# A change to a kernel

A Trainium2 kernel in Tile for eight cores. Each change is traced through the code before it is run; then its result is given, and at the end why.

## The inputs

From the reference program:

~~~python
kernel_name = 'mk_conv_preact_d2_conv_nhwc256_f8c1e7'
~~~

The reference program's inputs, by name, type and shape, before any split over the cores:

~~~text
x: bfloat16 [1, 128, 256, 256]
L0_conv_ln_w: bfloat16 [128, 256, 256]
L0_conv_ln_b: bfloat16 [128, 256, 256]
L0_conv_wq: bfloat16 [256, 128]
L0_conv_wk: bfloat16 [256, 128]
L0_conv_wv: bfloat16 [256, 128]
L0_conv_wb: bfloat16 [4, 128]
L0_conv_wg_w: bfloat16 [256, 128]
L0_conv_wg_b: bfloat16 [256]
L0_conv_wrep_w: bfloat16 [128, 256]
L0_conv_wrep_b: bfloat16 [128]
L1_conv_nonbatched_bias: bfloat16 [1, 8, 256, 256]
L1_conv_Wq: bfloat16 [256, 256]
L1_conv_Wk: bfloat16 [256, 256]
L1_conv_Wv: bfloat16 [256, 256]
L1_conv_Wg: bfloat16 [256, 256]
L1_conv_gating_bias: bfloat16 [256]
L1_conv_Wo: bfloat16 [256, 256]
L1_conv_bo: bfloat16 [256]
~~~

## The kernel

This version passes the check below. Parts that the changes do not touch are left out, as marked.

~~~python
import concourse.bass as bass
import concourse.tile as tile
from concourse import mybir
from concourse.libnrt import ArmIdentity
from concourse.masks import make_identity
from concourse.kernels.custom_comms.mesh import (
    tile_mesh_allgather_device,
    tile_mesh_alltoall_device,
)
from concourse.kernels.custom_comms.operand import get_peer_info
dt = mybir.dt
ACT = mybir.ActivationFunctionType
ALU = mybir.AluOpType
AX = mybir.AxisListType
NB_MAX = 48.0
BIAS_MAX = 30.0
REC_MAX = 1e18
REC_MIN = 1e-33
BF, FH, F32, FR = dt.bfloat16, dt.float16, dt.float32, dt.float32r
GROUPS = [list(range(8))]
CORE3 = ("core_a", "core_b", "hbm")
ROWS = 32
CH = 16
def input_shard_spec():
    return {
        "x": (None, None, CORE3, None),
        "L0_conv_ln_w": (None, CORE3, None),
        "L0_conv_ln_b": (None, CORE3, None),
    }
def kernel(tc, ins, outs):
    nc = tc.nc
    out = outs[0]
    PE, DVE, SC, POOL = nc.tensor, nc.vector, nc.scalar, nc.gpsimd
    stage = nc.dram_tensor("gather_stage", [8, CH, 256, 256], BF)
    with tc.sbuf_pool(name="const", bufs=1) as cp:
        id_b = cp.tile([128, 128], BF, name="id_b")
        id_h = cp.tile([128, 128], FH, name="id_h")
        ones_b = cp.tile([128, 128], BF, name="ones_b")
        ones_n = cp.tile([128, 128], BF, name="ones_n")
# ... lines 40 to 43 left out
        shift = cp.tile([128, 1], F32, name="shift")
        DVE.memset(shift[:], -20.0)
        shift1 = cp.tile([128, 1], F32, name="shift1")
        DVE.memset(shift1[:], 20.0)
        w1 = {n: cp.tile([128, 2, 256], BF, name="w1_" + n) for n in ("q", "k", "v", "g", "o")}
        nbT = cp.tile([128, 8, 2, 256], BF, name="nbT")
        gb1 = cp.tile([128, 2], F32, name="gb1")
        bo1 = cp.tile([128, 2], F32, name="bo1")
        bn2 = cp.tile([128, 2, 8, 6], F32, name="bn2")
        recs = cp.tile([128, 2 * ROWS, 4], F32, name="recs")
        lw = cp.tile([128, ROWS, 256], BF, name="lw", tag="A")
        raw1 = cp.tile([128, 13, 2, 256], BF, name="raw1")
        gbr = cp.tile([128, 4], BF, name="gbr")
        blk = cp.tile([128, 128], F32, name="blk")
        blk3 = blk[:].rearrange("p (g e) -> p g e", e=8)
        POOL.memset(blk[:], 1.0 / 64.0)
        POOL.affine_select(out=blk3, in_=blk3, compare_op=ALU.is_ge, fill=0.0, base=0,
                           pattern=[[-8, 16], [0, 8]], channel_multiplier=1)
        POOL.affine_select(out=blk3, in_=blk3, compare_op=ALU.is_ge, fill=0.0, base=7,
                           pattern=[[8, 16], [0, 8]], channel_multiplier=-1)
        Mp = [cp.tile([128, 2, 4, 32], BF, name=f"Mp{a}") for a in range(4)]
        for m in Mp:
            POOL.memset(m[:], 0.0)
        dummy = cp.tile([128, 2], F32, name="dummy")
        rmax = cp.tile([128, 2], F32, name="rmax")
        nbmax = cp.tile([128, 9], F32, name="nbmax")
        doubts = cp.tile([128, 4], F32, name="doubts")
        flag = cp.tile([128, 1], mybir.dt.int32, name="flag")
        ones_f = cp.tile([128, 128], F32, name="ones_f")
# ... lines 73 to 77 left out
        ):
            def bank(shape, dtype=F32, name="m"):
                return ps.tile(shape, dtype, name=name, tag="m", bufs=4)
            def pair_bank(shape, name="S"):
                return ps.tile(shape, F32, name=name, tag="S", bufs=2)
            x = lp.tile([128, ROWS, 256], BF, name="x")
            lb = lp.tile([128, ROWS, 256], BF, name="lb", tag="B")
            with tc.manual_schedule(engines={mybir.EngineType.SP}):
# ... lines 86 to 90 left out
                wqT = lp.tile([128, 256], FH, name="wqT")
                wkT = lp.tile([128, 256], FH, name="wkT")
                wgT = lp.tile([128, 256], FH, name="wgT")
                wvT = lp.tile([128, 256], FH, name="wvT")
                wbT = lp.tile([128, 4], FH, name="wbT")
                wrT = lp.tile([128, 2, 128], BF, name="wrT")
# ... lines 97 to 100 left out
                raw["wr"] = lp.tile([128, 256], BF, name="raw_wr")
                gb0 = lp.tile([128, 2], BF, name="gb0")
                gb0h = lp.tile([128, 2], F32, name="gb0h")
                rb0 = lp.tile([128, 128], BF, name="rb0")
                acc = [bank([128, 512], name=f"acc{a}") for a in range(2)]
                for t in range(16):
                    sq = wp.tile([128, 512], BF, name="sq", bufs=3)
# ... lines 108 to 114 left out
                st = lp.tile([128, 64], F32, name="st")
# ... lines 116 to 122 left out
                stall = lp.tile([128, 8, 64], F32, name="stall", tag="ga")
                tile_mesh_allgather_device(tc, stall[:], st[:], "R p f -> S p R f", replica_groups=GROUPS)
                DVE.tensor_copy(lb[:, 16:24, :8], stall[:, :, :8])
                raw["wb"] = lp.tile([4, 128], BF, name="raw_wb")
# ... lines 127 to 129 left out
                for n in ("wv", "wg_w", "wq", "wk"):
                    raw[n] = lp.tile([128, 2, 128], BF, name="raw_" + n)
# ... lines 132 to 143 left out
            tot = lp.tile([128, 64], F32, name="tot")
            DVE.tensor_reduce(tot[:], stall[:].rearrange("p r f -> p f r"), AX.X, ALU.add)
            mean, ex2 = tot[:, :32], tot[:, 32:]
            var = lp.tile([128, 32], F32, name="var")
            u = lp.tile([128, 32], F32, name="u")
            ratio = lp.tile([128, 32], F32, name="ratio")
            lnv = lp.tile([128, 1], F32, name="lnv")
            ma = lp.tile([128, 32], F32, name="ma")
# ... lines 152 to 155 left out
            DVE.tensor_tensor(ratio[:], ratio[:], var[:], ALU.mult)
            DVE.tensor_reduce(lnv[:], ratio[:], AX.X, ALU.add)
            DVE.tensor_scalar(lnv[:], lnv[:], 1.0 / 32.0, 1e-5, ALU.mult, ALU.add)
            SC.activation(u[:], u[:], ACT.Sqrt, scale=lnv[:])
            SC.activation(dummy[:], u[:, :2], ACT.Exp, scale=0.0)
            sd, u = u, lp.tile([128, 32], F32, name="u2")
            DVE.reciprocal(u[:], sd[:])
            DVE.scalar_tensor_tensor(ma[:], mean, -1.0, u[:], ALU.mult, ALU.mult)
            xl = lp.tile([128, ROWS * 256], FH, name="xl")
            xl3 = xl[:].rearrange("p (r j) -> p r j", j=256)
            vx = lp.tile([128, ROWS, 2, 4, 65], FH, name="vx")
            POOL.memset(vx[:, :, :, :, 64:65], 2.0)
            bloc = lp.tile([128, 2, 4, ROWS], FH, name="bloc")
            pbias = [bank([128, ROWS, 4], name="pbias") for _ in range(2)]
            wrp = lp.tile([128, 4, 64], BF, name="wrp")
            def centre(g):
                js = slice(8 * g, 8 * g + 8)
                if 6 <= g < 22:
                    SC.activation(
                        xl3[:, :, js], x[:, :, js], ACT.Identity, bias=ma[:, g : g + 1], scale=u[:, g : g + 1]
                    )
                else:
                    DVE.tensor_scalar(
                        xl3[:, :, js], x[:, :, js], mean[:, g : g + 1], u[:, g : g + 1], ALU.subtract, ALU.mult
                    )
            def affine(k, op, halves=((0, ROWS),)):
                w, o = ((lw, ALU.mult), (lb, ALU.add))[op]
                js = slice(64 * k, 64 * k + 64)
                for r0, r1 in halves:
                    eng = POOL if k == 3 else DVE
                    eng.tensor_tensor(xl3[:, r0:r1, js], xl3[:, r0:r1, js], w[:, r0:r1, js], o)
                if op == 0:
                    for t in range(4):
                        wb = bank([128, 512], name="warm1")
                        PE.matmul(wb[:], id_h[:], xl3[:, 8 * t : 8 * t + 8, js], start=True, stop=True)
            def weights():
                for n, dst, sc in (("wq", wqT, 0.125), ("wk", wkT, 1.0), ("wv", wvT, 1.0), ("wg_w", wgT, 1.0)):
                    pt = bank([128, 256], BF)
                    for t in range(2):
                        PE.transpose(pt[:, t * 128 : t * 128 + 128], raw[n][:, t], id_b[:])
                    SC.activation(dst[:], pt[:], ACT.Copy, scale=sc)
            def weights_out():
                DVE.tensor_scalar(gb0h[:], gb0[:], 0.5, None, ALU.mult)
                DVE.tensor_copy(wrp[:], raw["wr"][:].rearrange("o (c h) -> o h c", h=4))
                pt = bank([128, 2, 128], BF)
                for t in range(2):
                    PE.transpose(pt[:, t], wrp[:, 2 * t : 2 * t + 2].rearrange("o h c -> o (h c)"), id_b[:])
                DVE.tensor_copy(wrT[:], pt[:])
            def pair_bias(jt):
                for r in range(ROWS):
                    k0 = 256 * r + 128 * jt
                    PE.matmul(pbias[jt][:, r], xl[:, k0 : k0 + 128], wbT[:], start=True, stop=True)
                DVE.tensor_copy(bloc[:, jt], pbias[jt][:].rearrange("p r h -> p h r"))
            def values(r):
                if r % 4 == 0:
                    pv = pair_bank([128, 2, 2, 256], name="pv")
                    pvs = [pv[:, 0], pv[:, 1]]
                else:
                    pvs = [bank([128, 2, 256], name="pv1")[:] for q in range(2)]
                for q in range(2):
                    for jt in range(2):
                        k0 = 256 * (r + q) + 128 * jt
                        PE.matmul(pvs[q][:, jt], xl[:, k0 : k0 + 128], wvT[:], start=True, stop=True)
                if r % 4 == 0:
                    SC.copy(
                        vx[:, r : r + 2, :, :, :64].rearrange("p q t h c -> p (q t) h c"),
                        pv[:].rearrange("p q t (h c) -> p (q t) h c", h=4),
                    )
                else:
                    for q in range(2):
                        DVE.tensor_copy(vx[:, r + q, :, :, :64], pvs[q].rearrange("p t (h c) -> p t h c", h=4))
            EVERY = {
                mybir.EngineType.PE, mybir.EngineType.Activation, mybir.EngineType.DVE, mybir.EngineType.Pool,
            }
            with tc.manual_schedule(engines=EVERY):
                for g in [*range(24, 32), *range(8), *range(22, 24), *range(8, 22)]:
                    centre(g)
                affine(3, 0, ((0, 16), (16, 32)))
                affine(0, 0)
                affine(1, 0)
                affine(3, 1, ((16, 32), (0, 16)))
                affine(0, 1, ((16, 32), (0, 16)))
                affine(2, 0)
                affine(1, 1)
                affine(2, 1)
                pt = bank([128, 4], BF)
                PE.transpose(pt[:], raw["wb"][:], id_b[:4, :4])
                SC.copy(wbT[:], pt[:])
                pair_bias(0)
                weights()
                pair_bias(1)
                ball = lp.tile([128, 8, 256], FH, name="ball", tag="ga")
# ... lines 248 to 250 left out
                for r in range(0, ROWS, 2):
                    values(r)
                    if r == 8:
                        weights_out()
            def prepare(k):
                if k < 5:
                    pt = bank([128, 2, 2, 128], BF)
                    for jt in range(2):
                        for t in range(2):
                            PE.transpose(pt[:, jt, t], raw1[:, 8 + k, t, 128 * jt : 128 * jt + 128], id_b[:])
                    SC.copy(w1["qkvgo"[k]][:], pt[:].rearrange("p j t e -> p j (t e)"))
                elif k < 13:
                    h = k - 5
                    pt = bank([128, 2, 256], BF)
                    for kt in range(2):
                        for t in range(2):
                            PE.transpose(
                                pt[:, kt, 128 * t : 128 * t + 128], raw1[:, h, t, 128 * kt : 128 * kt + 128], id_b[:]
                            )
                    if h % 4:
                        SC.activation(nbT[:, h], pt[:], ACT.Exp)
                    else:
                        SC.copy(nbT[:, h], pt[:])
            top = lp.tile([128, 2], F32, name="top")
# ... lines 275 to 280 left out
            biasT = lp.tile([128, 2, 256], FH, name="biasT")
            biasE = lp.tile([128, 4, 2, 256], BF, name="biasE")
            def expand(h):
                src = ball[:].rearrange("p R (t h r) -> p h t R r", t=2, h=4)[:, h]
                if h == 0:
                    DVE.tensor_copy(biasT[:].rearrange("p t (R r) -> p t R r", R=8), src)
                else:
                    SC.activation(biasE[:, h].rearrange("p t (R r) -> p t R r", R=8), src, ACT.Exp)
            x1 = cp.tile([128, 2, 8, 2, CH, 16], FH, name="x1", tag="A")
            N0 = 2 * ROWS
            qs, ks, gts, Ps, os_, ogs = {}, {}, {}, {}, {}, {}
            qk = lp.tile([128, 2, 2, 2, 512], FR, name="qk", tag="B")
            Xs = []
            def swap(h):
                if h == 0:
                    Xs.append(cp.tile([128, 2, 8, 2, CH, 16], FH, name="X", tag="X"))
                X = Xs[0]
                tile_mesh_alltoall_device(
                    tc,
                    X[:, h].rearrange("p s j c i -> p s (j c i)"),
                    x1[:, h].rearrange("p s j c i -> p s (j c i)"),
                    replica_groups=GROUPS,
                )
            def gate(rr, g):
                if g == 0:
                    gts[rr] = wp.tile([128, 2, 512], FH, name="gT", bufs=6)
                pg = bank([128, 512], name="pg")
                PE.matmul(
                    pg[:], wgT[:, 128 * g : 128 * g + 128], xl[:, 512 * rr : 512 * rr + 512], start=True, stop=True
                )
                SC.activation(gts[rr][:, g], pg[:], ACT.Tanh, bias=gb0h[:, g : g + 1], scale=0.5)
            def project(rr, part):
                if part == 0:
                    qs[rr] = qk[:, 0, rr % 2]
                    ks[rr] = qk[:, 1, rr % 2]
                g = part // 2
                w, dst = ((wqT, qs[rr]), (wkT, ks[rr]))[part % 2]
                pq = bank([128, 512], name="pq")
                PE.matmul(
                    pq[:], w[:, 128 * g : 128 * g + 128], xl[:, 512 * rr : 512 * rr + 512], start=True, stop=True
                )
                if part % 2:
                    SC.copy(dst[:, g], pq[:])
                else:
                    DVE.tensor_copy(dst[:, g], pq[:])
            def scores(u):
                r, g = u // 2, u % 2
                qT, kT, c0 = qs[r // 2], ks[r // 2], 256 * (r % 2)
                S = pair_bank([128, 2, 2, 256])
                if g == 0:
                    PE.matmul(S[:, 0], id_h[:], biasT[:], start=True, stop=False)
                for kt in range(2):
                    for b in range(2):
                        pp = slice(64 * b, 64 * b + 64)
                        PE.matmul(
                            S[:, b, kt],
                            kT[pp, g, c0 + 128 * kt : c0 + 128 * kt + 128],
                            qT[pp, g, c0 : c0 + 256],
                            start=b + g > 0,
                            stop=b + g > 0 or kt == 1,
                        )
                Ps[u] = wp.tile([128, 2, 2, 256], BF, name="P", bufs=4)
                SC.activation(Ps[u][:], S[:], ACT.Exp, bias=shift[:])
            def scale(u):
                POOL.tensor_tensor(Ps[u][:, 1], Ps[u][:, 1], biasE[:, 2 * (u % 2) + 1], ALU.mult)
                if u % 2 == 1:
                    DVE.tensor_tensor(Ps[u][:, 0], Ps[u][:, 0], biasE[:, 2], ALU.mult)
            def average(u):
                r, g = u // 2, u % 2
                P = Ps.pop(u)
                if g == 0:
                    os_[r] = wp.tile([128, 2, 4, 64], FH, name="o")
                O = bank([128, 2, 2, 65], name="O")
                for qt in range(2):
                    for b in range(2):
                        for kt in range(2):
                            PE.matmul(
                                O[:, qt, b],
                                P[:, b, kt, 128 * qt : 128 * qt + 128],
                                vx[:, r, kt, 2 * g + b],
                                start=kt == 0,
                                stop=kt == 1,
                            )
                rec = recs[:, u].rearrange("p (t b) -> p t b", t=2)
                DVE.reciprocal(rec, O[:, :, :, 64])
                return O
            def divide(u, O):
                r, g = u // 2, u % 2
                rec = recs[:, u].rearrange("p (t b) -> p t b", t=2)
                DVE.tensor_tensor(
                    os_[r][:, :, 2 * g : 2 * g + 2],
                    O[:, :, :, :64],
                    rec.unsqueeze(3).to_broadcast([128, 2, 2, 64]),
                    ALU.mult,
                )
            def turn(r):
                o = os_.pop(r)
                oT = bank([128, 2, 256], FH, name="oT")
                for g in range(2):
                    for qt in range(2):
                        PE.transpose(
                            oT[:, g, 128 * qt : 128 * qt + 128],
                            o[:, qt, 2 * g : 2 * g + 2].rearrange("p h c -> p (h c)"),
                            id_h[:],
                        )
                ogs[r] = wp.tile([128, 2, 256], FH, name="og")
                DVE.scalar_tensor_tensor(
                    ogs[r][:], gts[r // 2][:, :, 256 * (r % 2) : 256 * (r % 2) + 256], 1.0, oT[:], ALU.add, ALU.mult
                )
# ... lines 390 to 406 left out
            ALL = {
                mybir.EngineType.PE, mybir.EngineType.Activation, mybir.EngineType.DVE, mybir.EngineType.Pool,
            }
            with tc.manual_schedule(engines=ALL):
                for part in range(4):
                    project(0, part)
                for rr in range(2):
                    for g in range(2):
                        gate(rr, g)
# ... lines 416 to 421 left out
                for u in range(N0 + 4):
                    if u + 1 < N0:
                        scores(u + 1)
                    if 0 <= u - 1 < N0:
                        O = average(u - 1)
                    if u // 4 + 1 < ROWS // 2:
                        project(u // 4 + 1, u % 4)
                    if u % 2 == 0 and u // 4 + 2 < ROWS // 2:
                        gate(u // 4 + 2, u % 4 // 2)
                    if 0 <= u - 1 < N0:
                        divide(u - 1, O)
                    if u % 2 == 1 and 0 <= u // 2 - 1 < ROWS:
                        turn(u // 2 - 1)
                    if u % 2 == 0 and 0 <= u // 2 - 2 < ROWS:
                        finish_row(u // 2 - 2)
                        if u // 2 - 2 == 15:
# ... lines 438 to 455 left out
        ):
            def bank(shape, dtype=F32, name="m"):
                return ps.tile(shape, dtype, name=name, tag="m", bufs=4)
            mvx = lp.tile([128, 5], F32, name="mvx")
            mv = mvx[:, :4].rearrange("p (a b) -> p a b", a=2)
            DVE.tensor_reduce(mvx[:, 4:5], doubts[:, 1:4], AX.X, ALU.add)
            tmp = lp.tile([128, 2], F32, name="tmp")
# ... lines 463 to 466 left out
            mva = lp.tile([128, 8, 5], F32, name="mva")
# ... lines 468 to 471 left out
            X = Xs[0]
            for h in range(8):
                DVE.tensor_reduce(
                    nbmax[:, h : h + 1],
                    raw1[:, h].rearrange("p t k -> p (t k)"),
                    AX.X,
                    ALU.max,
                    apply_absolute_value=True,
                )
            ms = lp.tile([128, 5], F32, name="ms")
            DVE.tensor_reduce(ms[:], mva[:].rearrange("p r f -> p f r"), AX.X, ALU.add)
            pst = bank([128, 2, 2])
            PE.matmul(pst[:].rearrange("p a b -> p (a b)"), blk[:], ms[:, :4], start=True, stop=True)
            gs = lp.tile([128, 2, 2], F32, name="gs")
            DVE.tensor_copy(gs[:], pst[:])
            rj = lp.tile([128, 2], F32, name="rj")
# ... lines 488 to 493 left out
            SC.activation(rj[:], rj[:], ACT.Sqrt)
            SC.activation(dummy[:], rj[:], ACT.Exp, scale=0.0)
            sd, rj = rj, lp.tile([128, 2], F32, name="rj2")
            DVE.reciprocal(rj[:], sd[:])
            pf = bank([128, 1], name="pf")
            DVE.tensor_reduce(nbmax[:, 8:9], nbmax[:, :8], AX.X, ALU.max)
            DVE.tensor_scalar(doubts[:, 0:1], nbmax[:, 8:9], NB_MAX, None, ALU.is_gt)
            DVE.tensor_tensor(doubts[:, 0:1], doubts[:, 0:1], ms[:, 4:5], ALU.add)
            PE.matmul(pf[:], ones_f[:], doubts[:, 0:1], start=True, stop=True)
            DVE.tensor_scalar(flag[:], pf[:], 0.0, None, ALU.is_gt)
            V = lp.tile([128, CH, 2, 8, 33], FH, name="V")
            POOL.memset(V[:, :, :, :, 32:33], 2.0)
            xn = lp.tile([128, 2, CH, 256], FH, name="xn")
            def normalise(c0, c1):
                for jt in range(2):
                    for h in range(2):
                        DVE.tensor_scalar(
                            xn[:, jt, c0:c1].rearrange("p c (s h i) -> p h s c i", s=8, h=2)[:, h],
                            X[:, h, :, jt, c0:c1],
                            gs[:, jt, 0:1],
                            rj[:, jt : jt + 1],
                            ALU.subtract,
                            ALU.mult,
                        )
            widen = lp.tile([128, 2, 128], FH, name="widen")
            offset = lp.tile([128, 2, 128], F32, name="offset")
            row = lp.tile([128, 256], F32, name="row")
            def residual():
                for jt in range(2):
                    POOL.tensor_scalar(widen[:, jt], id_h[:], sd[:, jt : jt + 1], None, ALU.mult)
                    POOL.tensor_scalar(
                        offset[:, jt], ones_f[:], gs[:, jt, 0:1], bo1[:, jt : jt + 1], ALU.mult, ALU.add
                    )
                    POOL.tensor_tensor(ident[:, jt], ones_f[:], id_h[:], ALU.mult)
            def residual_row():
                pr = bank([128, 256], name="pr")
                for jt in range(2):
                    PE.matmul(
                        pr[:, 128 * jt : 128 * jt + 128], offset[:, jt], ident[:, jt], start=True, stop=True
                    )
                SC.copy(row[:], pr[:])
            ident = lp.tile([128, 2, 128], F32, name="ident")
            with tc.collective(replica_groups=GROUPS, shared_outs=[stage[:]], sems=8, alternate_barrier_sems=True) as cc:
# ... lines 537 to 539 left out
                def arms():
                    for arm in tc.SwitchCoreId([mybir.EngineType.Pool], n=128):
                        rank = arm.logical % 8
                        yield arm, rank, arm.logical - rank
# ... lines 544 to 575 left out
                def where(n):
                    return n // 4, (n // 2) % 2, n % 2
                def project(c2, part):
                    if part == 0:
                        qs[c2] = wp.tile([128, 2, 2, 256], FH, name="qT1", bufs=3)
                        ks[c2] = wp.tile([128, 2, 2, 256], FH, name="kT1", bufs=3)
                        gs_[c2] = wp.tile([128, 2, 2, 256], FH, name="gT1", bufs=3)
                    if part < 6:
                        n, dst = (("q", qs[c2]), ("k", ks[c2]), ("g", gs_[c2]))[part // 2]
                        e = part % 2
                        pq = bank([128, 512], name="pq")
                        for jt in range(2):
                            PE.matmul(
                                pq[:],
                                w1[n][:, jt, 128 * e : 128 * e + 128],
                                xn[:, jt, 2 * c2 : 2 * c2 + 2].rearrange("p c i -> p (c i)"),
                                start=jt == 0,
                                stop=jt == 1,
                            )
                        d = dst[:, e].rearrange("p c i -> p (c i)")
                        if n == "q":
                            SC.activation(d, pq[:], ACT.Copy, scale=32.0**-0.5)
                        elif n == "k":
                            SC.copy(d, pq[:])
                        else:
                            SC.activation(d, pq[:], ACT.Tanh, bias=gb1[:, e : e + 1], scale=0.5)
                    else:
                        c = 2 * c2 + part - 6
                        pv = bank([128, 2, 256], name="pv")
                        for it in range(2):
                            for jt in range(2):
                                PE.matmul(
                                    pv[:, it],
                                    xn[:, jt, c, 128 * it : 128 * it + 128],
                                    w1["v"][:, jt],
                                    start=jt == 0,
                                    stop=jt == 1,
                                )
                        SC.copy(V[:, c, :, :, :32], pv[:].rearrange("p t (h d) -> p t h d", h=8))
                def scores(n1, n2):
# ... lines 616 to 618 left out
                    if two:
                        c, g, hp = where(n2)
                        for b in range(2):
                            S2[b] = ps.tile([128, 2, 256], F32, name="S2", tag="S2", bufs=2)
# ... lines 623 to 635 left out
                    if one:
                        for b in range(2):
                            S1[b] = ps.tile([128, 2, 256], F32, name="S1", tag="S1", bufs=2)
# ... lines 639 to 663 left out
                    if two:
                        P = Ps[n2] = wp.tile([128, 2, 2, 256], BF, name="P1", bufs=5)
# ... lines 666 to 671 left out
                    if one:
                        c, g, hp = where(n1)
                        m = Mp[(n1 // 2) % 4]
                        for b in range(2):
                            DVE.tensor_reduce(m[:, :, 2 * hp + b, 0], S1[b][:], AX.X, ALU.max, negate=True)
                def scale(n):
                    c, g, hp = where(n)
                    if hp:
                        POOL.tensor_tensor(Ps[n][:, 0], Ps[n][:, 0], nbT[:, 4 * g + 2], ALU.mult)
                def turn_max(G):
                    MT = bank([128, 256], BF, name="MT")
                    m = Mp[G % 4]
                    for qt in range(2):
                        PE.transpose(
                            MT[:, 128 * qt : 128 * qt + 128], m[:, qt].rearrange("p h e -> p (h e)"), id_b[:]
                        )
                    Mss[G] = wp.tile([128, 256], BF, name="Ms")
                    SC.copy(Mss[G][:], MT[:])
                def average(n):
                    c, g, hp = where(n)
                    P = Ps.pop(n)
                    if g == 0 and hp == 0:
                        os_[c] = wp.tile([128, 2, 256], FH, name="o1")
                    if hp == 0:
                        Os[n // 2] = bank([128, 2, 4, 33], name="O")
                    O = Os[n // 2]
                    for qt in range(2):
                        for b in range(2):
                            for kt in range(2):
                                PE.matmul(
                                    O[:, qt, 2 * hp + b],
                                    P[:, b, kt, 128 * qt : 128 * qt + 128],
                                    V[:, c, kt, 4 * g + 2 * hp + b],
                                    start=kt == 0,
                                    stop=kt == 1,
                                )
                    if hp == 1:
                        rec = wp.tile([128, 2, 4], F32, name="rec1")
                        DVE.reciprocal(rec[:], O[:, :, :, 32])
                        recs1[n // 2] = rec
                def divide(n):
                    c, g, hp = where(n)
                    if hp == 1:
                        O, rec = Os.pop(n // 2), recs1.pop(n // 2)
                        DVE.tensor_tensor(
                            os_[c][:, :, 128 * g : 128 * g + 128].rearrange("p t (h d) -> p t h d", h=4),
                            O[:, :, :, :32],
                            rec[:].unsqueeze(3).to_broadcast([128, 2, 4, 32]),
                            ALU.mult,
                        )
                def turn(c):
                    o = os_.pop(c)
                    oT = bank([128, 2, 256], FH, name="oT")
                    for g in range(2):
                        for qt in range(2):
                            PE.transpose(
                                oT[:, g, 128 * qt : 128 * qt + 128], o[:, qt, 128 * g : 128 * g + 128], id_h[:]
                            )
                    ogs[c] = wp.tile([128, 2, 256], FH, name="og1")
                    DVE.scalar_tensor_tensor(ogs[c][:], gs_[c // 2][:, :, c % 2], 1.0, oT[:], ALU.add, ALU.mult)
                def finish_channel(c):
                    og = ogs.pop(c)
                    ot = wp.tile([128, 2, 256], BF, name="ot", bufs=3)
# ... lines 735 to 752 left out
                with tc.manual_schedule(engines=ALL):
# ... lines 754 to 758 left out
                    for n in range(-4, N1 + 4):
# ... lines 760 to 771 left out
                        c = n // 4 - 1
# ... lines 773 to 788 left out
def exact(tc, ins, out):
    nc = tc.nc
    PE, DVE, SC, POOL = nc.tensor, nc.vector, nc.scalar, nc.gpsimd
    stage = nc.dram_tensor("gather_exact", [8, 8, 128, 1024], BF)
    with tc.sbuf_pool(name="x_const", bufs=1) as cp:
        id_b = cp.tile([128, 128], BF, name="id_b")
        id_h = cp.tile([128, 128], FH, name="id_h")
        ones_b = cp.tile([128, 128], BF, name="ones_b")
# ... lines 797 to 799 left out
        w1 = {n: cp.tile([128, 2, 256], BF, name="w1_" + n) for n in ("q", "k", "v", "g", "o")}
        Mp = [cp.tile([128, 2, 4, 32], BF, name=f"Mp{a}") for a in range(4)]
        for m in Mp:
            POOL.memset(m[:], 0.0)
        gb1 = cp.tile([128, 2], F32, name="gb1")
        bo1 = cp.tile([128, 256], BF, name="bo1")
        x1 = cp.tile([128, 8, 2, CH, ROWS], FH, name="x1")
        bn2 = cp.tile([128, 2, 8, 6], F32, name="bn2")
# ... lines 808 to 811 left out
        ):
            def bank(shape, dtype=F32, name="m"):
                return ps.tile(shape, dtype, name=name, tag="m", bufs=4)
            def pair_bank(shape, name="S"):
                return ps.tile(shape, F32, name=name, tag="S", bufs=2)
            x = lp.tile([128, ROWS, 256], BF, name="x")
            for t in range(4):
                nc.sync.dma_start(x[:, 8 * t : 8 * t + 8], ins["x"][0, :, 8 * t : 8 * t + 8])
            wqT = lp.tile([128, 256], FR, name="wqT")
            wkT = lp.tile([128, 256], FR, name="wkT")
            wgT = lp.tile([128, 256], FR, name="wgT")
            wvT = lp.tile([128, 256], FR, name="wvT")
            wbT = lp.tile([128, 4], FR, name="wbT")
            wrT = lp.tile([128, 2, 128], BF, name="wrT")
            raw = {}
            for n in ("wq", "wk", "wv", "wg_w"):
                raw[n] = lp.tile([128, 2, 128], BF, name="raw_" + n)
                nc.scalar.dma_start(raw[n][:], ins["L0_conv_" + n][:].rearrange("(t p) c -> p t c", p=128))
            raw["wb"] = lp.tile([4, 128], BF, name="raw_wb")
            nc.scalar.dma_start(raw["wb"][:], ins["L0_conv_wb"][:, :])
            raw["wr"] = lp.tile([128, 256], BF, name="raw_wr")
            nc.scalar.dma_start(raw["wr"][:], ins["L0_conv_wrep_w"][:, :])
            gb0 = lp.tile([128, 2], BF, name="gb0")
            nc.scalar.dma_start(gb0[:], ins["L0_conv_wg_b"][:].rearrange("(t p) -> p t", p=128))
            gb0h = lp.tile([128, 2], F32, name="gb0h")
            DVE.tensor_scalar(gb0h[:], gb0[:], 0.5, None, ALU.mult)
            rb0 = lp.tile([128, 128], BF, name="rb0")
# ... lines 839 to 848 left out
            wrp = lp.tile([128, 4, 64], BF, name="wrp")
# ... lines 850 to 854 left out
            for t in range(16):
                sq = wp.tile([128, 512], BF, name="sq")
# ... lines 857 to 860 left out
            st = lp.tile([128, 64], F32, name="st")
# ... lines 862 to 868 left out
            stall = lp.tile([128, 8, 64], F32, name="stall", tag="ga")
            tile_mesh_allgather_device(tc, stall[:], st[:], "R p f -> S p R f", replica_groups=GROUPS)
            tot = lp.tile([128, 64], F32, name="tot")
# ... lines 872 to 874 left out
            var = lp.tile([128, 32], F32, name="var")
            u = lp.tile([128, 32], F32, name="u")
            ratio = lp.tile([128, 32], F32, name="ratio")
            lnv = lp.tile([128, 1], F32, name="lnv")
# ... lines 879 to 887 left out
            mj = lp.tile([128, 256], F32, name="mj")
            aj = lp.tile([128, 256], F32, name="aj")
# ... lines 890 to 893 left out
            xl = lp.tile([128, ROWS * 256], FR, name="xl")
            vx = lp.tile([128, 64, 4, 65], FH, name="vx")
            gT = lp.tile([128, 2, ROWS * 256], FH, name="gT")
            POOL.memset(vx[:, :, :, 64:65], 1.0)
            pb = pair_bank([128, 64, 4], name="pb")
            for t in range(8):
                r = slice(4 * t, 4 * t + 4)
                lw = wp.tile([128, 4, 256], BF, name="lw")
                lb = wp.tile([128, 4, 256], BF, name="lb")
                nc.sync.dma_start(lw[:], ins["L0_conv_ln_w"][:, r])
                nc.sync.dma_start(lb[:], ins["L0_conv_ln_b"][:, r])
                t1 = wp.tile([128, 4, 256], F32, name="t1")
# ... lines 906 to 929 left out
            bloc = lp.tile([128, 2, 4, ROWS], FH, name="bloc")
# ... lines 931 to 933 left out
            ball = lp.tile([128, 8, 256], FH, name="ball", tag="ga")
# ... lines 935 to 937 left out
            biasT = lp.tile([128, 4, 2, 256], FH, name="biasT")
# ... lines 939 to 943 left out
            biasN = lp.tile([128, 4, 2, 256], FH, name="biasN")
# ... lines 945 to 952 left out
            for rr in range(ROWS // 2):
                qT = wp.tile([128, 2, 512], FR, name="qT")
                kT = wp.tile([128, 2, 512], FR, name="kT")
# ... lines 956 to 961 left out
                for r2 in range(2):
                    r = 2 * rr + r2
                    o = wp.tile([128, 2, 4, 64], FH, name="o")
                    m = Mp[r % 4]
                    for h in range(4):
                        pp = slice(64 * (h % 2), 64 * (h % 2) + 64)
                        S = bank([128, 2, 256], name="S1")
# ... lines 969 to 978 left out
                    MT = bank([128, 256], BF, name="MT")
# ... lines 980 to 983 left out
                    Ms = wp.tile([128, 256], BF, name="Ms0")
                    SC.copy(Ms[:], MT[:])
                    for g in range(2):
                        S = pair_bank([128, 2, 2, 256])
# ... lines 988 to 1011 left out
                        P = wp.tile([128, 2, 2, 256], BF, name="P", bufs=3)
                        SC.activation(P[:], S[:], ACT.Exp)
                        O = bank([128, 2, 2, 65])
# ... lines 1015 to 1024 left out
                        den = wp.tile([128, 2, 2], F32, name="den")
                        rec = wp.tile([128, 2, 2], F32, name="rec")
# ... lines 1027 to 1042 left out
                    og = wp.tile([128, 2, 256], FH, name="og")
# ... lines 1044 to 1065 left out
        ):
            def bank(shape, dtype=F32, name="m"):
                return ps.tile(shape, dtype, name=name, tag="m", bufs=4)
            def pair_bank(shape, name="S"):
                return ps.tile(shape, F32, name=name, tag="S", bufs=2)
            nbT = lp.tile([128, 8, 2, 256], BF, name="nbT")
            nbN = lp.tile([128, 8, 2, 256], BF, name="nbN")
            for n, key in (("q", "Wq"), ("k", "Wk"), ("v", "Wv"), ("g", "Wg"), ("o", "Wo")):
                rw = wp.tile([128, 2, 256], BF, name="rw")
# ... lines 1075 to 1090 left out
            gbr = lp.tile([128, 2], BF, name="gbr")
# ... lines 1092 to 1094 left out
            blk = lp.tile([128, 128], F32, name="blk")
# ... lines 1096 to 1101 left out
            mv = lp.tile([128, 2, 2], F32, name="mv")
            tmp = lp.tile([128, 2], F32, name="tmp")
# ... lines 1104 to 1107 left out
            mva = lp.tile([128, 8, 4], F32, name="mva")
# ... lines 1109 to 1111 left out
            X = lp.tile([128, 8, 2, CH, ROWS], FH, name="X")
# ... lines 1113 to 1118 left out
            ms = lp.tile([128, 4], F32, name="ms")
# ... lines 1120 to 1122 left out
            gs = lp.tile([128, 2, 2], F32, name="gs")
            DVE.tensor_copy(gs[:], pst[:])
            rj = lp.tile([128, 2], F32, name="rj")
# ... lines 1126 to 1130 left out
            xn = lp.tile([128, 2, CH, 256], FH, name="xn")
# ... lines 1132 to 1141 left out
            Xr = lp.tile([128, 2, CH, 256], FH, name="Xr")
# ... lines 1143 to 1145 left out
            V = lp.tile([128, CH, 2, 8, 33], FH, name="V")
            POOL.memset(V[:, :, :, :, 32:33], 1.0)
            with tc.collective(replica_groups=GROUPS, shared_outs=[stage[:]], sems=8, alternate_barrier_sems=True) as cc:
# ... lines 1149 to 1183 left out
                for c2 in range(CH // 2):
                    qT = wp.tile([128, 2, 2, 256], FH, name="qT1")
                    kT = wp.tile([128, 2, 2, 256], FH, name="kT1")
                    gT1 = wp.tile([128, 2, 2, 256], FH, name="gT1")
# ... lines 1188 to 1205 left out
                    ot = wp.tile([128, 2, 2, 256], BF, name="ot")
                    for cc2 in range(2):
# ... lines 1208 to 1219 left out
                        o = wp.tile([128, 2, 256], FH, name="o1")
                        for g in range(2):
                            m = Mp[(2 * c + g) % 4]
                            for hp in range(2):
                                S = pair_bank([128, 2, 2, 256])
# ... lines 1225 to 1244 left out
                            MT = bank([128, 256], BF, name="MT")
# ... lines 1246 to 1251 left out
                            Ms = wp.tile([128, 256], BF, name="Ms")
                            SC.copy(Ms[:], MT[:])
                            O = bank([128, 2, 4, 33], name="O")
                            for hp in range(2):
                                S = pair_bank([128, 2, 2, 256])
# ... lines 1257 to 1277 left out
                                P = wp.tile([128, 2, 2, 256], BF, name="P1", bufs=3)
# ... lines 1279 to 1289 left out
                            den = wp.tile([128, 2, 4], F32, name="den1")
                            rec = wp.tile([128, 2, 4], F32, name="rec1")
# ... lines 1292 to 1305 left out
                        og = wp.tile([128, 2, 256], FH, name="og1")
# ... lines 1307 to 1326 left out
~~~

## The check

Each version is built for the chip and then run in the instruction-level simulator with its race detector on. The run must end, and the outputs must be finite and agree with the reference within bounds. A version can fail by a data race, a semaphore race, a deadlock, NaN or inf, wrong values, a read of memory that it has not written, or a refusal by the build. The simulator fills memory that was never written with NaN and refuses most reads of bytes that still belong to an earlier tile. Tile gives a tile its slot at its first write; tiles of one tag take their slots in the order in which the code first writes them, while other ready work may be reordered; a deadlock over slots is found when the kernel is built. The race detector takes semaphore waits and drains, with what follows from them, as order. Queue order serves between TensorE's matmuls and transposes, except in the row-tile case below; on another engine it does not order a compute instruction's write after an earlier compute instruction's read, whatever the distance. It also counts as data races, when nothing orders them, two engines on one PSUM bank and 32-partition quadrant, reads included; two matmuls from different row tiles of one tiling mode into one bank and quadrant; and two Pool instructions in which different Q7 cores both read or both write the same 16 partitions, the cores being counted from each operand's start partition. A wait on an engine's compute instruction covers its earlier compute instructions. Most reads of SBUF or PSUM bytes last written under another tensor's name are refused, padding included.

## Change 1, to the kernel above

~~~diff
--- before.py
+++ after.py
@@ -157,37 +157,42 @@
             DVE.tensor_reduce(lnv[:], ratio[:], AX.X, ALU.add)
             DVE.tensor_scalar(lnv[:], lnv[:], 1.0 / 32.0, 1e-5, ALU.mult, ALU.add)
             SC.activation(u[:], u[:], ACT.Sqrt, scale=lnv[:])
-            SC.activation(dummy[:], u[:, :2], ACT.Exp, scale=0.0)
             sd, u = u, lp.tile([128, 32], F32, name="u2")
             DVE.reciprocal(u[:], sd[:])
             DVE.scalar_tensor_tensor(ma[:], mean, -1.0, u[:], ALU.mult, ALU.mult)
             xl = lp.tile([128, ROWS * 256], FH, name="xl")
             xl3 = xl[:].rearrange("p (r j) -> p r j", j=256)
-            vx = lp.tile([128, ROWS, 2, 4, 65], FH, name="vx")
-            POOL.memset(vx[:, :, :, :, 64:65], 2.0)
+            tn = lp.tile([128, ROWS, 256], F32, name="tn", tag="V0")
             bloc = lp.tile([128, 2, 4, ROWS], FH, name="bloc")
             pbias = [bank([128, ROWS, 4], name="pbias") for _ in range(2)]
             wrp = lp.tile([128, 4, 64], BF, name="wrp")
             def centre(g):
                 js = slice(8 * g, 8 * g + 8)
-                if 6 <= g < 22:
+                if g < 16:
                     SC.activation(
-                        xl3[:, :, js], x[:, :, js], ACT.Identity, bias=ma[:, g : g + 1], scale=u[:, g : g + 1]
+                        tn[:, :, js], x[:, :, js], ACT.Identity, bias=ma[:, g : g + 1], scale=u[:, g : g + 1]
                     )
                 else:
                     DVE.tensor_scalar(
-                        xl3[:, :, js], x[:, :, js], mean[:, g : g + 1], u[:, g : g + 1], ALU.subtract, ALU.mult
+                        tn[:, :, js], x[:, :, js], mean[:, g : g + 1], u[:, g : g + 1], ALU.subtract, ALU.mult
                     )
-            def affine(k, op, halves=((0, ROWS),)):
-                w, o = ((lw, ALU.mult), (lb, ALU.add))[op]
-                js = slice(64 * k, 64 * k + 64)
-                for r0, r1 in halves:
-                    eng = POOL if k == 3 else DVE
-                    eng.tensor_tensor(xl3[:, r0:r1, js], xl3[:, r0:r1, js], w[:, r0:r1, js], o)
-                if op == 0:
-                    for t in range(4):
-                        wb = bank([128, 512], name="warm1")
-                        PE.matmul(wb[:], id_h[:], xl3[:, 8 * t : 8 * t + 8, js], start=True, stop=True)
+            def affine(j0, j1, op):
+                js = slice(j0, j1)
+                if j0 >= 160:
+                    if op == 0:
+                        POOL.tensor_tensor(tn[:, :, js], tn[:, :, js], lw[:, :, js], ALU.mult)
+                    else:
+                        for rs in (slice(16, 32), slice(0, 16)):
+                            POOL.tensor_tensor(xl3[:, rs, js], tn[:, rs, js], lb[:, rs, js], ALU.add)
+                elif op == 0:
+                    DVE.tensor_tensor(xl3[:, :, js], tn[:, :, js], lw[:, :, js], ALU.mult)
+                else:
+                    for rs in (slice(16, 32), slice(0, 16)):
+                        DVE.tensor_tensor(xl3[:, rs, js], xl3[:, rs, js], lb[:, rs, js], ALU.add)
+            def warm_up(j0):
+                for t in range(4):
+                    wb = bank([128, 512], name="warm1")
+                    PE.matmul(wb[:], id_h[:], xl3[:, 8 * t : 8 * t + 8, j0 : j0 + 64], start=True, stop=True)
             def weights():
                 for n, dst, sc in (("wq", wqT, 0.125), ("wk", wkT, 1.0), ("wv", wvT, 1.0), ("wg_w", wgT, 1.0)):
                     pt = bank([128, 256], BF)
@@ -206,52 +211,55 @@
                     k0 = 256 * r + 128 * jt
                     PE.matmul(pbias[jt][:, r], xl[:, k0 : k0 + 128], wbT[:], start=True, stop=True)
                 DVE.tensor_copy(bloc[:, jt], pbias[jt][:].rearrange("p r h -> p h r"))
-            def values(r):
-                if r % 4 == 0:
-                    pv = pair_bank([128, 2, 2, 256], name="pv")
-                    pvs = [pv[:, 0], pv[:, 1]]
+            def values(r, how):
+                n = 2 if how == "two" else 1
+                if n == 2:
+                    pv = pair_bank([128, 2, 2, 256], name="pv")[:]
                 else:
-                    pvs = [bank([128, 2, 256], name="pv1")[:] for q in range(2)]
-                for q in range(2):
+                    pv = bank([128, 1, 2, 256], name="pv1")[:]
+                for q in range(n):
                     for jt in range(2):
                         k0 = 256 * (r + q) + 128 * jt
-                        PE.matmul(pvs[q][:, jt], xl[:, k0 : k0 + 128], wvT[:], start=True, stop=True)
-                if r % 4 == 0:
-                    SC.copy(
-                        vx[:, r : r + 2, :, :, :64].rearrange("p q t h c -> p (q t) h c"),
-                        pv[:].rearrange("p q t (h c) -> p (q t) h c", h=4),
-                    )
+                        PE.matmul(pv[:, q, jt], xl[:, k0 : k0 + 128], wvT[:], start=True, stop=True)
+                dst = vx[:, r : r + n, :, :, :64].rearrange("p q t h c -> p (q t) h c")
+                src = pv.rearrange("p q t (h c) -> p (q t) h c", h=4)
+                if how == "dve":
+                    DVE.tensor_copy(dst, src)
                 else:
-                    for q in range(2):
-                        DVE.tensor_copy(vx[:, r + q, :, :, :64], pvs[q].rearrange("p t (h c) -> p t h c", h=4))
+                    SC.copy(dst, src)
             EVERY = {
                 mybir.EngineType.PE, mybir.EngineType.Activation, mybir.EngineType.DVE, mybir.EngineType.Pool,
             }
             with tc.manual_schedule(engines=EVERY):
-                for g in [*range(24, 32), *range(8), *range(22, 24), *range(8, 22)]:
+                for g in range(26):
+                    centre(g + 20 if g < 6 else g - 6)
+                for g in range(26, 32):
                     centre(g)
-                affine(3, 0, ((0, 16), (16, 32)))
-                affine(0, 0)
-                affine(1, 0)
-                affine(3, 1, ((16, 32), (0, 16)))
-                affine(0, 1, ((16, 32), (0, 16)))
-                affine(2, 0)
-                affine(1, 1)
-                affine(2, 1)
+                affine(160, 208, 0)
+                affine(208, 256, 0)
+                affine(0, 64, 0)
+                affine(160, 208, 1)
+                affine(0, 64, 1)
+                affine(208, 256, 1)
+                affine(64, 128, 0)
+                warm_up(0)
+                affine(128, 160, 0)
+                affine(64, 128, 1)
+                affine(128, 160, 1)
+                SC.activation(dummy[:], u[:, :2], ACT.Exp, scale=0.0)
                 pt = bank([128, 4], BF)
                 PE.transpose(pt[:], raw["wb"][:], id_b[:4, :4])
                 SC.copy(wbT[:], pt[:])
+                weights()
+                warm_up(0)
                 pair_bias(0)
-                weights()
                 pair_bias(1)
+                vx = lp.tile([128, ROWS, 2, 4, 65], FH, name="vx", tag="V0")
+                POOL.memset(vx[:, :, :, :, 64:65], 2.0)
                 ball = lp.tile([128, 8, 256], FH, name="ball", tag="ga")
                 tile_mesh_allgather_device(
                     tc, ball[:], bloc[:].rearrange("p t h r -> p (t h r)"), "R p f -> S p R f", replica_groups=GROUPS
                 )
-                for r in range(0, ROWS, 2):
-                    values(r)
-                    if r == 8:
-                        weights_out()
             def prepare(k):
                 if k < 5:
                     pt = bank([128, 2, 2, 128], BF)
@@ -408,11 +416,22 @@
                 mybir.EngineType.PE, mybir.EngineType.Activation, mybir.EngineType.DVE, mybir.EngineType.Pool,
             }
             with tc.manual_schedule(engines=ALL):
+                values(0, "two")
                 for part in range(4):
                     project(0, part)
-                for rr in range(2):
-                    for g in range(2):
-                        gate(rr, g)
+                for r in (2, 3):
+                    values(r, "dve")
+                values(4, "two")
+                for r in (6, 7):
+                    values(r, "dve")
+                for g in range(2):
+                    gate(0, g)
+                values(8, "two")
+                for r in (10, 11):
+                    values(r, "dve")
+                for g in range(2):
+                    gate(1, g)
+                weights_out()
                 expand(0)
                 scores(0)
                 expand(1)
@@ -430,6 +449,9 @@
                         gate(u // 4 + 2, u % 4 // 2)
                     if 0 <= u - 1 < N0:
                         divide(u - 1, O)
+                    if 12 + 2 * u < ROWS:
+                        values(12 + 2 * u, "act")
+                        values(13 + 2 * u, "dve")
                     if u % 2 == 1 and 0 <= u // 2 - 1 < ROWS:
                         turn(u // 2 - 1)
                     if u % 2 == 0 and 0 <= u // 2 - 2 < ROWS:
@@ -470,14 +492,6 @@
             )
             swap(1)
             X = Xs[0]
-            for h in range(8):
-                DVE.tensor_reduce(
-                    nbmax[:, h : h + 1],
-                    raw1[:, h].rearrange("p t k -> p (t k)"),
-                    AX.X,
-                    ALU.max,
-                    apply_absolute_value=True,
-                )
             ms = lp.tile([128, 5], F32, name="ms")
             DVE.tensor_reduce(ms[:], mva[:].rearrange("p r f -> p f r"), AX.X, ALU.add)
             pst = bank([128, 2, 2])
@@ -495,12 +509,6 @@
             SC.activation(dummy[:], rj[:], ACT.Exp, scale=0.0)
             sd, rj = rj, lp.tile([128, 2], F32, name="rj2")
             DVE.reciprocal(rj[:], sd[:])
-            pf = bank([128, 1], name="pf")
-            DVE.tensor_reduce(nbmax[:, 8:9], nbmax[:, :8], AX.X, ALU.max)
-            DVE.tensor_scalar(doubts[:, 0:1], nbmax[:, 8:9], NB_MAX, None, ALU.is_gt)
-            DVE.tensor_tensor(doubts[:, 0:1], doubts[:, 0:1], ms[:, 4:5], ALU.add)
-            PE.matmul(pf[:], ones_f[:], doubts[:, 0:1], start=True, stop=True)
-            DVE.tensor_scalar(flag[:], pf[:], 0.0, None, ALU.is_gt)
             V = lp.tile([128, CH, 2, 8, 33], FH, name="V")
             POOL.memset(V[:, :, :, :, 32:33], 2.0)
             xn = lp.tile([128, 2, CH, 256], FH, name="xn")
@@ -537,6 +545,22 @@
                 pas = {a.logical: a.pa for a in (ArmIdentity(k, n=128) for k in range(128))}
                 blocks = [(0, 3)] + [(c, c + 2) for c in range(3, 15, 2)] + [(15, 16)]
                 block_of = {c: b for b, (lo, hi) in enumerate(blocks) for c in range(lo, hi)}
+                def check(h):
+                    if h < 8:
+                        DVE.tensor_reduce(
+                            nbmax[:, h : h + 1],
+                            raw1[:, h].rearrange("p t k -> p (t k)"),
+                            AX.X,
+                            ALU.max,
+                            apply_absolute_value=True,
+                        )
+                        return
+                    pf = bank([128, 1], name="pf")
+                    DVE.tensor_reduce(nbmax[:, 8:9], nbmax[:, :8], AX.X, ALU.max)
+                    DVE.tensor_scalar(doubts[:, 0:1], nbmax[:, 8:9], NB_MAX, None, ALU.is_gt)
+                    DVE.tensor_tensor(doubts[:, 0:1], doubts[:, 0:1], ms[:, 4:5], ALU.add)
+                    PE.matmul(pf[:], ones_f[:], doubts[:, 0:1], start=True, stop=True)
+                    DVE.tensor_scalar(flag[:], pf[:], 0.0, None, ALU.is_gt)
                 def arms():
                     for arm in tc.SwitchCoreId([mybir.EngineType.Pool], n=128):
                         rank = arm.logical % 8
@@ -577,8 +601,8 @@
                     return n // 4, (n // 2) % 2, n % 2
                 def project(c2, part):
                     if part == 0:
-                        qs[c2] = wp.tile([128, 2, 2, 256], FH, name="qT1", bufs=3)
-                        ks[c2] = wp.tile([128, 2, 2, 256], FH, name="kT1", bufs=3)
+                        qs[c2] = wp.tile([128, 2, 2, 256], FR, name="qT1", bufs=3)
+                        ks[c2] = wp.tile([128, 2, 2, 256], FR, name="kT1", bufs=3)
                         gs_[c2] = wp.tile([128, 2, 2, 256], FH, name="gT1", bufs=3)
                     if part < 6:
                         n, dst = (("q", qs[c2]), ("k", ks[c2]), ("g", gs_[c2]))[part // 2]
@@ -769,6 +793,8 @@
                             residual_row()
                         if n == 2:
                             normalise(8, 16)
+                        if n % 4 == 2 and 0 <= n // 4 - 2 < 9:
+                            check(n // 4 - 2)
                         c = n // 4 - 1
                         if 0 <= n - 1 < N1:
                             average(n - 1)
~~~

### Trace

1. The diff, in order.
 - Hunk 1: the dummy Exp moves later. `vx` is no longer created here, and an F32 `tn` in tag "V0" takes its place. `centre` writes `tn`, with Activation for g < 16 and DVE otherwise. `affine` is re-cut by columns, and `warm_up` becomes its own function.
 - Hunk 2: `values(r, how)` handles one or two rows. The EVERY block is reordered, with `weights()` now before `pair_bias(0)`. `vx` is created in tag "V0" after `pair_bias(1)`. The loop of `values` with `weights_out()` at r == 8 goes.
 - Hunk 3: at the head of the ALL block, `values` calls for rows 0 to 11 are mixed with `project`, `gate(0, g)` and `gate(1, g)`; then comes `weights_out()`.
 - Hunk 4: the u loop writes the remaining rows of `vx`.
 - Hunks 5 to 7: the `nbmax`, `doubts` and `flag` work moves into `check(h)`.
 - Hunk 8: `qT1` and `kT1` go from FH to FR.
 - Hunk 9: `check(n // 4 - 2)` is called inside the n loop.

2. Does `centre` still cover every column? `centre(g + 20 if g < 6 else g - 6)` for g = 0..5 gives 20..25, and for g = 6..25 gives 0..19; the second loop gives 26..31. All 32 groups of 8 columns are written once, so all 256 columns of `tn` are filled before any multiply on them. The operands are SBUF on Activation and DVE, with [128, 1] scalars, which is legal.

3. `affine` by hand. Columns 160–207 and 208–255 run on Pool: op 0 is `tn = tn * lw`, op 1 is `xl3 = tn + lb` in two row halves. Columns 0–63, 64–127 and 128–159 run on DVE: op 0 is `xl3 = tn * lw`, op 1 is `xl3 += lb`. Each range gets op 0 before op 1, and the five ranges tile 0..255. On Pool all operands start at partition 0, so each Q7 core keeps to its own 16 partitions and no cross-core sharing arises. Cross-engine dependencies on these tiles are tracked by Tile, since `manual_schedule` lists engines without adding any printed semaphore code. `warm_up(0)` reads columns 0–63, written by `affine(0, 64, 0)` and `affine(0, 64, 1)` above it.

4. Tag "V0": can `vx` deadlock against `tn`? `tn` takes 32 * 256 * 4 = 32768 bytes per partition, `vx` 32 * 2 * 4 * 65 * 2 = 33280 bytes. If the tag has one slot, `vx` gets it at `POOL.memset(vx[:, :, :, :, 64:65], 2.0)`, after the last reader of `tn`. Those readers are the `affine` calls, all issued earlier and none waiting on `vx`. Growth over the old `vx` is nil, and no cycle is visible.

5. Dummy Exp: `SC.activation(dummy[:], u[:, :2], ACT.Exp, scale=0.0)` now comes after `sd, u = u, lp.tile(...)`, so `u` means `u2`. `DVE.reciprocal(u[:], sd[:])` has filled that one, so the read is of written data.

6. PSUM in `values`: a "two" call takes [128, 2, 2, 256] F32, 4096 bytes, two banks as before; the others take [128, 1, 2, 256], 2048 bytes, one bank. Each matmul writes 256 columns inside one bank. The rearranged source has four (q t) groups for n = 2 and two for n = 1, matching `dst`. Nothing is wrong with the shapes.

7. Is every row of `vx` written before `average` reads it? Before the loop: 0 and 1, 2, 3, 4 and 5, 6, 7, 8 and 9, 10, 11. In the loop, trip u writes 12 + 2u and 13 + 2u: u = 0 gives 12 and 13, u = 5 gives 22 and 23, u = 9 gives 30 and 31. `average(u - 1)` reads row (u - 1) // 2, which reaches 12 at u = 25. Column 64 comes from the memset. The closing condition is `if 12 + 2 * u < ROWS`.

8. Moving `weights_out()` needs the same question for everything it writes: `gb0h`, `wrp` and `wrT`. Its first line is `DVE.tensor_scalar(gb0h[:], gb0[:], 0.5, None, ALU.mult)`. The reader of `gb0h` is `gate`: `SC.activation(gts[rr][:, g], pg[:], ACT.Tanh, bias=gb0h[:, g : g + 1], scale=0.5)`. Formerly the call stood in the EVERY block, after `values(8)`, and every gate was in the later ALL block. So the old order was write, then read.

9. The new order in the ALL block: `values(0, "two")`, four `project(0, part)`, `values` for rows 2 to 7, then `for g in range(2): gate(0, g)`, `values` for rows 8 to 11, `for g in range(2): gate(1, g)`, and only then `weights_out()`. The first `gate(0, 0)` reads `gb0h[:, 0:1]`, and three more gates read the tile before its write. Does another line write it earlier? `weights()` writes only `wqT`, `wkT`, `wvT` and `wgT`; the creation `gb0h = lp.tile([128, 2], F32, name="gb0h")` writes nothing. `weights_out` fills the whole [128, 2] tile by itself, and no other printed line of `kernel` writes that name. The write in `exact` is to a different tile of a different function. Left-out lines of the load section could in principle write it, but nothing printed suggests so.

10. Could scheduling rescue it? Dependencies follow the order in which the code issues accesses. With the read first, the later write is a write-after-read and waits for the four gates. So the scaling in `weights_out()` cannot be moved ahead of them. At the read the tile has had no first write and therefore no slot of its own; the bytes are unwritten or an earlier tile's.

11. `wrT` and `wrp`: the output projection for a row comes in `finish_row`, first called at u = 4, after `weights_out()`. That order holds, although the body of `finish_row` is left out.

12. `check`: `n % 4 == 2` with n // 4 - 2 = 0..8 gives n = 10, 14, ..., 42. The h < 8 calls fill `nbmax[:, 0:8]` by n = 38, and n = 42 takes the maximum and writes `flag`. `ms` is written well before. Where `flag` is read is left out.

13. FR `qT1` and `kT1`: 4096 against 2048 bytes each, three buffers each, so 12288 bytes more in the second phase; the pool total cannot be formed. Both operands of their product change together, and Activation already writes FR in the first phase with `SC.copy(dst[:, g], pq[:])`. The matmul lines in `scores` are left out, so the FR use there stays open.

14. Weighing. The only fault that follows from printed lines is the read of `gb0h` by `gate(0, 0)` before `weights_out()` writes it. It holds on every schedule and is met in the first phase. The forecast is a read of never-written memory, caught when the tile is read without a prior write; had it run on, NaN through Tanh would follow.

Verdict before the run: it reads memory that it has not written, or goes out of bounds (chance of passing: 4 in 100).

### Result

The version read memory that it had not written, or went out of bounds.

~~~text
concourse.bass_interp.WorkerFailure: Worker process crashed during simulation: 1 (exit code 1), 2 (exit code 1), 3 (exit code 1), 4 (exit code 1), 5 (exit code 1), 6 (exit code 1), 7 (exit code 1), 8 (exit code 1)
Worker 1 raised RuntimeError: Attempt to read data for sbuf tensor gb0h_209 (id: 46) accessed memory that's uninitialized
(The other workers' errors are in this exception's `raised`, and on stderr.)
~~~

## Trying a fix

Steps 8 to 10 found this fault. Worker 1's message names tensor `gb0h_209`, id 46, in SBUF: the tile read by `gate(0, g)` ahead of `weights_out()`. A repair must issue the scaling before the first gate; moving that line alone keeps the transposes at their new place.

~~~diff
--- before.py
+++ after.py
@@ -201,5 +201,4 @@
                     SC.activation(dst[:], pt[:], ACT.Copy, scale=sc)
             def weights_out():
-                DVE.tensor_scalar(gb0h[:], gb0[:], 0.5, None, ALU.mult)
                 DVE.tensor_copy(wrp[:], raw["wr"][:].rearrange("o (c h) -> o h c", h=4))
                 pt = bank([128, 2, 128], BF)
@@ -425,4 +424,5 @@
                 for r in (6, 7):
                     values(r, "dve")
+                DVE.tensor_scalar(gb0h[:], gb0[:], 0.5, None, ALU.mult)
                 for g in range(2):
                     gate(0, g)
~~~

The scaling fills both columns of `gb0h` before any gate is issued, so each Tanh depends on that write. No tile, PSUM bank or matmul is added, and the space total is unchanged. What remains is a second fault that the crash hid: the FR operands in the left-out second-phase `scores`, the later write of `flag`, or the reuse of tag "V0". The build already accepted the slots, so passing is likely. Chance of passing: 82 in 100.

The patched version passed the check.

The run confirms that the early scaling closes the fault and that the rest of the change passes with it; the patched version was not run on a chip. The patch gives up no part of the change: only the scaling moves, and the transposes and the two copies stay where the change put them. The head of `weights()` would be another place for the line.

## Why change 1 failed

The deciding rule is the stated check, which refuses a read of memory never written. Tile takes its order from the order in which the code issues the accesses, so a write issued after a read waits for that read and cannot supply it. Before the change, the call at `if r == 8:` in the EVERY block stood ahead of every gate and protected them.

A chip would be harmed too (not run): the Trainium skill's ScalarE page says an ACTIVATE adds its bias before the function, so whatever bytes lay there would enter the gates of rr 0 and 1, rows 0 to 3.

The trace in hindsight. The forecast before the run of the change was right, and by the true cause. Steps 8 to 10 decided it. Their one reservation, that left-out load lines "could in principle write it", is settled by the message. Steps 11, 12 and 13 left open the body of `finish_row`, the reader of `flag` and the matmul lines for the FR `qT1` and `kT1`. The patched version keeps the V0 reuse, `check(h)` and the FR tiles, so the check accepts them there, space included; it settles nothing about the chip. The trace named no second fault, and the run showed none.

To carry over. When a helper that writes several tiles is moved later, list every tile it writes and find the first reader of each in the new issue order; here `weights_out` looked like output-weight setup but also prepared the gate bias.
